# First full version of an edge-conditioned GNN layer: hand-synchronised five-engine pipeline with gathers, per-edge weight matrices and a windowed one-hot scatter

A Trainium2 kernel in raw Bass, reviewed for correctness before it was run.

## The reference

~~~python
import numpy as np
import jax
import jax.numpy as jnp
def _softmax(x, axis=-1):
    return jax.nn.softmax(x, axis=axis)
def _gelu(x):
    return jax.nn.gelu(x, approximate=True)
def _silu(x):
    return jax.nn.silu(x)
def _sigmoid(x):
    return jax.nn.sigmoid(x)
def _layernorm(x, axis=-1, eps=1e-05):
    m = jnp.mean(x, axis=axis, keepdims=True)
    v = jnp.var(x, axis=axis, keepdims=True)
    return (x - m) / jnp.sqrt(v + eps)
def _scatter_add(tgt, idx, src, axis=0):
    return tgt.at[idx].add(src)
def _segment_sum(src, seg, n):
    return jax.ops.segment_sum(src, seg, n)
kernel_name = 'mk_gnn_preln_d1_gnn_r32_d316df'
def setup_inputs(seed: int=0):
    np.random.seed(seed)
    _w = jnp.asarray
    def _rec_inputs():
        import jax
        import jax.numpy as jnp
        _gk = jax.random.key(seed)
        x = -0.0009044 + 1 * jax.random.normal(jax.random.fold_in(_gk, 1), (3125, 16), jnp.float32)
        src = jax.random.randint(jax.random.fold_in(_gk, 2), (100000,), 0, 3125, jnp.int32)
        dst = jnp.minimum((3125 * jax.random.uniform(jax.random.fold_in(_gk, 3), (100000,)) ** 2.0).astype(jnp.int32), 99999)
        _o = jnp.argsort(dst, stable=True)
        src = src[_o]
        dst = dst[_o]
        edge_attr_8 = 0.000398945 + 1.00003 * jax.random.normal(jax.random.fold_in(_gk, 11), (100000, 8), jnp.float32)
        return (x, src, dst, edge_attr_8)
    x, src, dst, edge_attr_8 = _rec_inputs()
    def _L0_gnn_setup():
        import jax, jax.numpy as jnp
        import numpy as np
        N_NODES = 3125
        N_EDGES = 25000
        IN_C = 16
        OUT_C = 16
        EDGE_DIM = 8
        HIDDEN = 64
        def _layernorm(h, w, b, eps=1e-05):
            mu = jnp.mean(h, axis=-1, keepdims=True)
            var = jnp.mean(jnp.square(h - mu), axis=-1, keepdims=True)
            return (h - mu) * jax.lax.rsqrt(var + eps) * w + b
        key = jax.random.key(seed)
        ks = jax.random.split(key, 12)
        x = jax.random.normal(ks[0], (N_NODES, IN_C), dtype=jnp.float32)
        edge_index = jax.random.randint(ks[1], (2, N_EDGES), 0, N_NODES, dtype=jnp.int64)
        edge_attr = jax.random.normal(ks[2], (N_EDGES, EDGE_DIM), dtype=jnp.float32)
        s1 = 1.0 / np.sqrt(EDGE_DIM)
        s2 = 1.0 / np.sqrt(HIDDEN)
        s3 = 1.0 / np.sqrt(IN_C)
        W1 = jax.random.uniform(ks[3], (EDGE_DIM, HIDDEN), jnp.float32, -s1, s1)
        b1 = jax.random.uniform(ks[4], (HIDDEN,), jnp.float32, -s1, s1)
        W2 = jax.random.uniform(ks[5], (HIDDEN, OUT_C * IN_C), jnp.float32, -s2, s2)
        b2 = jax.random.uniform(ks[6], (OUT_C * IN_C,), jnp.float32, -s2, s2)
        root = jax.random.uniform(ks[7], (IN_C, OUT_C), jnp.float32, -s3, s3)
        bias = jnp.zeros((OUT_C,), jnp.float32)
        ln_w = jnp.ones((OUT_C,), jnp.float32)
        ln_b = jnp.zeros((OUT_C,), jnp.float32)
        return {'x': x, 'edge_index': edge_index, 'edge_attr': edge_attr, 'W1': W1, 'b1': b1, 'W2': W2, 'b2': b2, 'root': root, 'bias': bias, 'ln_w': ln_w, 'ln_b': ln_b}
    _L0_gnn_all = _L0_gnn_setup()
    _L0_gnn_in = {k: v for k, v in _L0_gnn_all.items() if k in ('W1', 'b1', 'W2', 'b2', 'root', 'bias', 'ln_w', 'ln_b')}
    del _L0_gnn_all
    return {'x': x, 'src': src, 'dst': dst, 'edge_attr_8': edge_attr_8, 'L0_gnn_W1': _L0_gnn_in['W1'], 'L0_gnn_b1': _L0_gnn_in['b1'], 'L0_gnn_W2': _L0_gnn_in['W2'], 'L0_gnn_b2': _L0_gnn_in['b2'], 'L0_gnn_root': _L0_gnn_in['root'], 'L0_gnn_bias': _L0_gnn_in['bias'], 'L0_gnn_ln_w': _L0_gnn_in['ln_w'], 'L0_gnn_ln_b': _L0_gnn_in['ln_b']}
def reference(x, src, dst, edge_attr_8, L0_gnn_W1, L0_gnn_b1, L0_gnn_W2, L0_gnn_b2, L0_gnn_root, L0_gnn_bias, L0_gnn_ln_w, L0_gnn_ln_b):
    import jax
    import jax.numpy as jnp
    def _L0_gnn_ref(x, edge_index, edge_attr, W1, b1, W2, b2, root, bias, ln_w, ln_b):
        import jax, jax.numpy as jnp
        import numpy as np
        N_NODES = 3125
        N_EDGES = 25000
        IN_C = 16
        OUT_C = 16
        EDGE_DIM = 8
        HIDDEN = 64
        def _layernorm(h, w, b, eps=1e-05):
            mu = jnp.mean(h, axis=-1, keepdims=True)
            var = jnp.mean(jnp.square(h - mu), axis=-1, keepdims=True)
            return (h - mu) * jax.lax.rsqrt(var + eps) * w + b
        src = edge_index[0]
        dst = edge_index[1]
        h = jax.nn.silu(edge_attr @ W1 + b1)
        We = (h @ W2 + b2).reshape(-1, IN_C, OUT_C)
        msg = jnp.einsum('ei,eio->eo', x[src], We)
        summed = jax.ops.segment_sum(msg, dst, num_segments=N_NODES)
        cnt = jax.ops.segment_sum(jnp.ones_like(dst, dtype=x.dtype), dst, num_segments=N_NODES)
        aggr = summed / jnp.maximum(cnt, 1.0)[:, None]
        out = aggr + x @ root + bias
        out = _layernorm(out, ln_w, ln_b)
        return jax.nn.silu(out + x)
    edge_index = jnp.stack([src, dst])
    h = jnp.maximum(_layernorm(x, axis=-1), 0.0)
    x = x + _L0_gnn_ref(h, edge_index, edge_attr_8, L0_gnn_W1, L0_gnn_b1, L0_gnn_W2, L0_gnn_b2, L0_gnn_root, L0_gnn_bias, L0_gnn_ln_w, L0_gnn_ln_b)
    return x
_drawn_inputs = setup_inputs
def setup_inputs(seed=0):
    import zlib
    import numpy as np
    out = dict(_drawn_inputs(seed))
    spreads = {'L0_gnn_bias': (0.0, 0.1), 'L0_gnn_ln_w': (1.0, 0.2), 'L0_gnn_ln_b': (0.0, 0.1)}
    factors = {}
    for name, (base, spread) in spreads.items():
        noise = np.random.default_rng([zlib.crc32(name.encode()), seed]).standard_normal(out[name].shape)
        drawn = base * np.exp(spread * noise) if base else spread * noise
        out[name] = jnp.asarray(drawn.astype(out[name].dtype))
    for name, factor in factors.items():
        out[name] = (out[name] * factor).astype(out[name].dtype)
    return out
~~~

## The kernel

A first version; none has passed the check yet.

The kernel computes the pre-norm, the edge MLP, the per-edge 16x16 matrices, the message products, the mean aggregation over sorted destinations, the root term, the second norm and the residual in one launch. Edges go in 196 groups of 512. Loads and gathers use four buffers; the compute stages use two. Each group's range of 128-node windows is found on chip, and a one-hot matmul adds its messages and counts into one PSUM accumulator that stays resident for the whole run. All ordering is by explicit semaphores, with counting registers where trip counts are known only at run time.

~~~python
import concourse.bass as bass
from concourse import mybir
from contextlib import ExitStack
P = 128
N_NODES = 3125
N_EDGES = 100000
C = 16
ED = 8
HID = 64
TILES = 4
GE = TILES * P
NG = -(-N_EDGES // GE)
WINS = -(-N_NODES // P)
MC = C + 1
PAD_DST = WINS * P
BUFS = 4
EPS = 1e-5
def gnn_layer(nc, x, edge_t, edge_ix, dst_rows, w1, b1, w2e, root, rows, x_table, span_table, out):
    fp32, i32 = mybir.dt.float32, mybir.dt.int32
    ALU, ACT, AX = mybir.AluOpType, mybir.ActivationFunctionType, mybir.AxisListType
    ROWS2 = NG // 2
    FULL = N_NODES // P
    REST = N_NODES - FULL * P
    KC = P // C
    CH = -(-WINS // KC)
    with ExitStack() as ctx:
        def sb(name, shape, dt=fp32):
            return ctx.enter_context(nc.sbuf_tensor(name, shape, dt))
        def ps(name, shape):
            return ctx.enter_context(nc.psum_tensor(name, shape, fp32))
        def sem(name):
            return ctx.enter_context(nc.semaphore(name))
        x_in = sb("x_in", [P, WINS, C])
        xh = sb("xh", [P, WINS, C])
        sq = sb("sq", [P, WINS, C])
        cen = sb("cen", [P, WINS, C])
        root_part = sb("root_part", [P, WINS, C])
        stat = sb("stat", [P, 4, WINS])
        row_params = sb("row_params", [P, 3, C])
        ident = sb("ident", [P, P])
        root_diag = sb("root_diag", [P, P])
        xT = sb("xT", [P, CH, P])
        node_i = sb("node_i", [P, WINS * P], i32)
        node_f = sb("node_f", [P, WINS * P])
        dst_sb = sb("dst_sb", [ROWS2, 2, GE], i32)
        span_f = sb("span_f", [ROWS2, 2, 2], i32)
        span_w = sb("span_w", [ROWS2, 2, 2], i32)
        spans = sb("spans", [1, NG * 2], i32)
        w1_sb = sb("w1_sb", [ED, HID])
        b1_sb = sb("b1_sb", [HID, 1])
        w2_sb = sb("w2_sb", [HID + 1, C * C])
        ea = [sb(f"ea{i}", [ED, GE]) for i in range(BUFS)]
        ix = [sb(f"ix{i}", [P, 2 * TILES], i32) for i in range(BUFS)]
        xg = [sb(f"xg{i}", [P, TILES, C]) for i in range(BUFS)]
        hT = [sb(f"hT{i}", [HID + 1, GE]) for i in range(2)]
        prod = [sb(f"prod{i}", [P, TILES, C, C]) for i in range(2)]
        msg = [sb(f"msg{i}", [P, TILES, MC]) for i in range(2)]
        onehot = sb("onehot", [P, TILES, P])
        acc = ps("acc", [P, 512])
        hps = [ps(f"hps{i}", [P, 512]) for i in range(2)]
        we = [ps(f"we{i}", [P, TILES, C * C]) for i in range(2)]
        pT = ps("pT", [P, 512])
        s_x = sem("s_x")
        s_par = sem("s_par")
        s_w = sem("s_w")
        s_dst = sem("s_dst")
        s_ones = sem("s_ones")
        s_iota = sem("s_iota")
        s_id0 = sem("s_id0")
        s_id = sem("s_id")
        s_dz = sem("s_dz")
        s_diag = sem("s_diag")
        s_v = sem("s_v")
        s_var = sem("s_var")
        s_sd = sem("s_sd")
        s_xh = sem("s_xh")
        s_table = sem("s_table")
        s_xT = sem("s_xT")
        s_xTc = sem("s_xTc")
        s_root = sem("s_root")
        s_spanw = sem("s_spanw")
        s_spand = sem("s_spand")
        s_span = sem("s_span")
        s_ea = [sem(f"s_ea{i}") for i in range(BUFS)]
        s_ix = [sem(f"s_ix{i}") for i in range(BUFS)]
        s_gath = [sem(f"s_gath{i}") for i in range(BUFS)]
        s_hps = sem("s_hps")
        s_h = sem("s_h")
        s_we = sem("s_we")
        s_prod = sem("s_prod")
        s_msg = sem("s_msg")
        s_oh = sem("s_oh")
        s_scat = sem("s_scat")
        s_pre = sem("s_pre")
        s_act = sem("s_act")
        s_fin = sem("s_fin")
        s_out = sem("s_out")
        block = ctx.enter_context(nc.Block())
        def buf(n):
            return n % BUFS
        def rounds(n, b):
            return (n - b) // BUFS + 1
        def loop_groups(eng, step):
            for b in range(BUFS):
                step(b, b, b, False, 1)
            with eng.Fori(1, NG // BUFS - 1) as it:
                for b in range(BUFS):
                    step(it * BUFS + b, b, None, False, it + 1)
            for b in range(BUFS):
                step(NG - BUFS + b, b, None, b == BUFS - 1, NG // BUFS)
        @block.sync
        def _(sp):
            sp.dma_start(x_in[:, :, :], x.rearrange("(w p) c -> p w c", p=P)).then_inc(s_x, 16)
            sp.dma_start(row_params[:, :, :], rows).then_inc(s_par, 16)
            sp.dma_start(dst_sb[:, :, :], dst_rows.rearrange("(r h) e -> r h e", h=2)).then_inc(s_dst, 16)
            def load(n, b, early, last, k):
                if early is None:
                    sp.wait_ge(s_hps, n - BUFS + 1)
                sp.dma_start(ea[b][:, :], edge_t[bass.ds(n, 1), :, :].rearrange("a f e -> (a f) e")).then_inc(s_ea[b], 16)
                if early is None:
                    sp.wait_ge(s_prod, n - BUFS + 2)
                sp.dma_start(ix[b][:, :], edge_ix[bass.ds(n, 1), :, :].rearrange("a p t -> (a p) t")).then_inc(s_ix[b], 16)
            for b in range(BUFS):
                load(b, b, b, False, 1)
            sp.wait_ge(s_xh, 1)
            sp.dma_start(x_table.rearrange("(w p) c -> p w c", p=P), xh[:, :, :]).then_inc(s_table, 16)
            sp.wait_ge(s_spanw, 1)
            sp.dma_start(span_table.rearrange("(r k) -> r k", k=4), span_w[:, :, :].rearrange("r a b -> r (a b)")).then_inc(s_spand, 16)
            sp.wait_ge(s_spand, 16)
            sp.dma_start(spans[:, :], span_table.rearrange("(a k) -> a k", a=1)).then_inc(s_span, 16)
            with sp.Fori(1, NG // BUFS - 1) as it:
                for b in range(BUFS):
                    load(it * BUFS + b, b, None, False, it + 1)
            for b in range(BUFS):
                load(NG - BUFS + b, b, None, False, NG // BUFS)
            sp.wait_ge(s_table, 16)
            sp.wait_ge(s_fin, 1)
            sp.dma_start(out[0:FULL * P, :].rearrange("(w p) c -> p w c", p=P), cen[:, 0:FULL, :]).then_inc(s_out, 16)
            sp.dma_start(out[FULL * P:N_NODES, :], cen[0:REST, FULL, :]).then_inc(s_out, 16)
            sp.wait_ge(s_out, 32)
        @block.gpsimd
        def _(pool):
            nc.gpsimd.memset(ident[:, :], 0.0).then_inc(s_id0, 1)
            nc.gpsimd.memset(root_diag[:, :], 0.0).then_inc(s_dz, 1)
            pool.wait_ge(s_id0, 1)
            nc.gpsimd.affine_select(out=ident[:, :], in_=ident[:, :], compare_op=ALU.not_equal, fill=1.0,
                                    base=0, pattern=[[-1, P]], channel_multiplier=1).then_inc(s_id, 1)
            nc.gpsimd.iota(node_i[:, :], pattern=[[1, WINS * P]], base=0, channel_multiplier=0).then_inc(s_iota, 1)
            pool.wait_ge(s_table, 16)
            multiplied = pool.alloc_register("groups_multiplied")
            pool.reg_mov(multiplied, 1)
            def gather(n, b, early, last, k):
                if early is None and not isinstance(n, int):
                    so_far = pool.snap(multiplied, min_val=1, max_val=NG)
                    filled = pool.snap(16 * k)
                    pool.wait_ge(s_ix[b], filled)
                    pool.wait_ge(s_prod, so_far)
                    pool.reg_add(multiplied, multiplied, 1)
                else:
                    pool.wait_ge(s_ix[b], 16 * k)
                    if early is None:
                        pool.wait_ge(s_prod, n - BUFS + 1)
                for t in range(TILES):
                    pool.indirect_dma_start(
                        out=xg[b][:, t, :], out_offset=None, in_=x_table,
                        in_offset=bass.IndirectOffsetOnAxis(ap=ix[b][:, t:t + 1], axis=0)).then_inc(s_gath[b], 16)
            loop_groups(pool, gather)
        @block.scalar
        def _(act):
            act.dma_start(w1_sb[:, :], w1).then_inc(s_w, 16)
            act.dma_start(b1_sb[:, :], b1).then_inc(s_w, 16)
            act.dma_start(w2_sb[:, :], w2e).then_inc(s_w, 16)
            act.wait_ge(s_dz, 1)
            for k in range(KC):
                act.dma_start(root_diag[k * C:(k + 1) * C, k * C:(k + 1) * C], root).then_inc(s_diag, 16)
            act.wait_ge(s_var, 1)
            nc.scalar.activation(stat[:, 2, :], stat[:, 1, :], ACT.Sqrt).then_inc(s_sd, 1)
            act.wait_ge(s_w, 48)
            def silu(n, b, early, last, k):
                act.wait_ge(s_hps, n + 1)
                if early is None or early >= 2:
                    act.wait_ge(s_we, n - 1)
                nc.scalar.activation(hT[b % 2][0:HID, :], hps[b % 2][0:HID, :], ACT.Silu,
                                     bias=b1_sb[:, 0:1]).then_inc(s_h, 1)
            loop_groups(act, silu)
            act.wait_ge(s_var, 2)
            nc.scalar.activation(stat[:, 2, :], stat[:, 1, :], ACT.Sqrt).then_inc(s_sd, 1)
            act.wait_ge(s_pre, 1)
            nc.scalar.activation(sq[:, :, :], cen[:, :, :], ACT.Silu).then_inc(s_act, 1)
        @block.tensor
        def _(pe):
            pe.wait_ge(s_xh, 1)
            pe.wait_ge(s_id, 1)
            xh_flat = xh[:, :, :].rearrange("p w c -> p (w c)")
            for k in range(CH):
                cols = min(P, WINS * C - k * P)
                last = nc.tensor.transpose(pT[0:cols, k * P:(k + 1) * P], xh_flat[:, k * P:k * P + cols], ident[:, :])
            last.then_inc(s_xT, 1)
            pe.wait_ge(s_xTc, 1)
            pe.wait_ge(s_diag, 16 * KC)
            for k in range(CH):
                cols = min(P, WINS * C - k * P)
                last = nc.tensor.matmul(pT[:, k * P:k * P + cols], xT[0:cols, k, :], root_diag[0:cols, 0:cols],
                                        start=True, stop=True)
            last.then_inc(s_root, 1)
            def hidden(n, b, early, k):
                pe.wait_ge(s_ea[b], 16 * k)
                if early is None or early >= 2:
                    pe.wait_ge(s_h, n - 1)
                nc.tensor.matmul(hps[b % 2][0:HID, :], w1_sb[:, :], ea[b][:, :], start=True, stop=True).then_inc(s_hps, 1)
            def edge_matrices(n, b, early):
                pe.wait_ge(s_h, n + 1)
                if early is None or early >= 2:
                    pe.wait_ge(s_prod, n - 1)
                for t in range(TILES):
                    last = nc.tensor.matmul(we[b % 2][:, t, :], hT[b % 2][:, t * P:(t + 1) * P], w2_sb[:, :],
                                            start=True, stop=True)
                last.then_inc(s_we, 1)
            def scatter(n, b):
                lo = pe.value_load(spans[0:1, bass.ds(2 * n, 1)], min_val=0, max_val=WINS - 1)
                hi = pe.value_load(spans[0:1, bass.ds(2 * n + 1, 1)], min_val=0, max_val=WINS - 1)
                if isinstance(n, int):
                    pe.wait_ge(s_msg, n + 1)
                else:
                    pe.wait_ge(s_msg, pe.snap(messages, min_val=BUFS, max_val=NG))
                    pe.reg_add(messages, messages, 1)
                with pe.Fori(lo, hi + 1) as w:
                    pe.reg_add(done, done, 1)
                    pe.wait_ge(s_oh, pe.snap(done, min_val=1, max_val=NG * WINS))
                    for t in range(TILES):
                        last = nc.tensor.matmul(acc[:, bass.ds(w * MC, MC)], onehot[:, t, :], msg[b % 2][:, t, :],
                                                start=False, stop=False, skip_group_check=True)
                    last.then_inc(s_scat, 1)
            pe.wait_ge(s_w, 48)
            pe.wait_ge(s_ones, 3)
            pe.wait_ge(s_span, 16)
            done = pe.alloc_register("windows_done")
            pe.reg_mov(done, 0)
            messages = pe.alloc_register("message_groups")
            pe.reg_mov(messages, BUFS)
            hidden(0, 0, 0, 1)
            def step(n, b, early, last, k):
                if not last:
                    nb = (b + 1) % BUFS
                    hidden(n + 1, nb, None if early is None or early == BUFS - 1 else early + 1,
                           k + 1 if nb == 0 else k)
                edge_matrices(n, b, early)
                if early != 0:
                    scatter(n - 1, (b - 1) % BUFS)
            loop_groups(pe, step)
            scatter(NG - 1, BUFS - 1)
        @block.vector
        def _(dve):
            chain = [0]
            def link(ins):
                chain[0] += 1
                ins.then_inc(s_v, 1)
                dve.wait_ge(s_v, chain[0])
            def wide(ap, k=C):
                return ap.rearrange("p (w a) -> p w a", a=1).to_broadcast([P, WINS, k])
            def norm(dst, src, sd_at):
                link(nc.vector.tensor_reduce(stat[:, 0, :], src, axis=AX.X, op=ALU.add))
                link(nc.vector.tensor_scalar(stat[:, 3, :], stat[:, 0, :], 1.0 / C, None, ALU.mult))
                link(nc.vector.tensor_tensor(dst, src, wide(stat[:, 3, :]), ALU.subtract))
                link(nc.vector.tensor_tensor(sq[:, :, :], dst, dst, ALU.mult))
                link(nc.vector.tensor_reduce(stat[:, 0, :], sq[:, :, :], axis=AX.X, op=ALU.add))
                nc.vector.tensor_scalar(stat[:, 1, :], stat[:, 0, :], 1.0 / C, EPS, ALU.mult, ALU.add).then_inc(s_var, 1)
                dve.wait_ge(s_sd, sd_at)
                link(nc.vector.reciprocal(stat[:, 3, :], stat[:, 2, :]))
                link(nc.vector.tensor_tensor(dst, dst, wide(stat[:, 3, :]), ALU.mult))
            dve.wait_ge(s_x, 16)
            norm(cen[:, :, :], x_in[:, :, :], 1)
            nc.vector.tensor_scalar(xh[:, :, :], cen[:, :, :], 0.0, None, ALU.max).then_inc(s_xh, 1)
            dve.wait_ge(s_dst, 16)
            nc.vector.tensor_reduce(span_f[:, :, 0], dst_sb[:, :, :], axis=AX.X, op=ALU.min)
            link(nc.vector.tensor_reduce(span_f[:, :, 1], dst_sb[:, :, :], axis=AX.X, op=ALU.max))
            link(nc.vector.tensor_scalar(span_f[:, :, :], span_f[:, :, :], float(N_NODES - 1), None, ALU.min))
            nc.vector.tensor_scalar(span_w[:, :, :], span_f[:, :, :], 7, None, ALU.arith_shift_right).then_inc(s_spanw, 1)
            nc.vector.memset(acc[:, :], 0.0).then_inc(s_ones, 1)
            for i in range(2):
                nc.vector.memset(msg[i][:, :, C:MC], 1.0)
                nc.vector.memset(hT[i][HID:HID + 1, :], 1.0).then_inc(s_ones, 1)
            dve.wait_ge(s_iota, 1)
            link(nc.vector.tensor_copy(node_f[:, :], node_i[:, :]))
            dve.wait_ge(s_xT, 1)
            full = (WINS * C) // P
            nc.vector.tensor_copy(xT[:, 0:full, :], pT[:, 0:full * P].rearrange("p (k n) -> p k n", n=P))
            rest = WINS * C - full * P
            nc.vector.tensor_copy(xT[0:rest, full, :], pT[0:rest, full * P:(full + 1) * P]).then_inc(s_xTc, 1)
            dve.wait_ge(s_root, 1)
            dve.wait_ge(s_par, 16)
            def param(k):
                return row_params[:, k:k + 1, :].to_broadcast([P, WINS, C])
            link(nc.vector.tensor_tensor(root_part[:, :, :], pT[:, 0:WINS * C].rearrange("p (w c) -> p w c", c=C),
                                         param(0), ALU.add))
            dve.wait_ge(s_span, 16)
            made = dve.alloc_register("windows_made")
            dve.reg_mov(made, 0)
            def step(n, b, early, last, k):
                lo = dve.value_load(spans[0:1, bass.ds(2 * n, 1)], min_val=0, max_val=WINS - 1)
                hi = dve.value_load(spans[0:1, bass.ds(2 * n + 1, 1)], min_val=0, max_val=WINS - 1)
                dve.wait_ge(s_gath[b], 16 * TILES * k)
                dve.wait_ge(s_we, n + 1)
                xs = xg[b][:, :, :].rearrange("p t (a c) -> p t a c", a=1).to_broadcast([P, TILES, C, C])
                nc.vector.tensor_tensor(prod[b % 2][:, :, :, :], we[b % 2][:, :, :].rearrange("p t (o i) -> p t o i", i=C),
                                        xs, ALU.mult).then_inc(s_prod, 1)
                dve.wait_ge(s_prod, n + 1)
                nc.vector.tensor_reduce(msg[b % 2][:, :, 0:C], prod[b % 2][:, :, :, :], axis=AX.X, op=ALU.add).then_inc(s_msg, 1)
                with dve.Fori(lo, hi + 1) as w:
                    dve.wait_ge(s_scat, dve.snap(made, min_val=0, max_val=NG * WINS))
                    for t in range(TILES):
                        oh = nc.vector.tensor_scalar(onehot[:, t, :], node_f[:, bass.ds(w * P, P)],
                                                     ix[b][:, TILES + t:TILES + t + 1], None, ALU.is_equal)
                    oh.then_inc(s_oh, 1)
                    dve.reg_add(made, made, 1)
            loop_groups(dve, step)
            dve.wait_ge(s_scat, dve.snap(made, min_val=0, max_val=NG * WINS))
            sums = acc[:, 0:WINS * MC].rearrange("p (w c) -> p w c", c=MC)
            link(nc.vector.tensor_scalar(stat[:, 0, :], sums[:, :, C], 1.0, None, ALU.max))
            link(nc.vector.reciprocal(stat[:, 3, :], stat[:, 0, :]))
            link(nc.vector.tensor_tensor(cen[:, :, :], sums[:, :, 0:C], wide(stat[:, 3, :]), ALU.mult))
            link(nc.vector.tensor_tensor(root_part[:, :, :], cen[:, :, :], root_part[:, :, :], ALU.add))
            norm(cen[:, :, :], root_part[:, :, :], 2)
            link(nc.vector.tensor_tensor(cen[:, :, :], cen[:, :, :], param(1), ALU.mult))
            link(nc.vector.tensor_tensor(cen[:, :, :], cen[:, :, :], param(2), ALU.add))
            nc.vector.tensor_tensor(cen[:, :, :], cen[:, :, :], xh[:, :, :], ALU.add).then_inc(s_pre, 1)
            dve.wait_ge(s_act, 1)
            nc.vector.tensor_tensor(cen[:, :, :], sq[:, :, :], x_in[:, :, :], ALU.add).then_inc(s_fin, 1)
def kernel(x, src, dst, edge_attr_8, L0_gnn_W1, L0_gnn_b1, L0_gnn_W2, L0_gnn_b2, L0_gnn_root, L0_gnn_bias,
           L0_gnn_ln_w, L0_gnn_ln_b):
    import numpy as np
    import concourse.bacc as bacc
    from concourse.bass_utils import run_bass_kernel_spmd as run
    pad = NG * GE - N_EDGES
    src_p = np.pad(np.asarray(src), (0, pad)).reshape(NG, TILES, P)
    dst_p = np.pad(np.asarray(dst), (0, pad), constant_values=PAD_DST).reshape(NG, TILES, P)
    ea_p = np.pad(np.asarray(edge_attr_8), ((0, pad), (0, 0))).reshape(NG, GE, ED)
    w2e = np.concatenate([np.asarray(L0_gnn_W2), np.asarray(L0_gnn_b2)[None, :]], 0).reshape(HID + 1, C, C)
    arrays = {
        "x": np.pad(np.asarray(x), ((0, WINS * P - N_NODES), (0, 0))),
        "edge_t": ea_p.transpose(0, 2, 1),
        "edge_ix": np.concatenate([src_p, dst_p], 1).transpose(0, 2, 1),
        "dst_rows": dst_p.reshape(NG, GE),
        "w1": np.asarray(L0_gnn_W1),
        "b1": np.asarray(L0_gnn_b1)[:, None],
        "w2e": w2e.transpose(0, 2, 1).reshape(HID + 1, C * C),
        "root": np.asarray(L0_gnn_root),
        "rows": np.broadcast_to(np.stack([np.asarray(L0_gnn_bias), np.asarray(L0_gnn_ln_w), np.asarray(L0_gnn_ln_b)]),
                                (P, 3, C)),
    }
    arrays = {k: np.ascontiguousarray(v) for k, v in arrays.items()}
    nc = bacc.Bacc("TRN2", target_bir_lowering=False, num_devices=1)
    aps = [nc.dram_tensor(k, v.shape, mybir.dt.from_np(v.dtype), kind="ExternalInput").ap() for k, v in arrays.items()]
    x_table = nc.dram_tensor("x_table", (WINS * P, C), mybir.dt.float32, kind="Internal").ap()
    span_table = nc.dram_tensor("span_table", (NG * 2,), mybir.dt.int32, kind="Internal").ap()
    out = nc.dram_tensor("out", (N_NODES, C), mybir.dt.float32, kind="ExternalOutput").ap()
    gnn_layer(nc, *aps, x_table, span_table, out)
    return run(nc, [arrays], core_ids=[0]).results[0]["out"]
~~~

## The check

The check is the build for the chip, then a run in the instruction-level simulator with its race detector on. The run must end, and the outputs must be finite and agree with the reference within bounds. The ways it can end:

A. it passes
B. a data race: two accesses to the same memory (SBUF, PSUM or DRAM) that nothing orders, a PSUM bank conflict among them
C. a semaphore race: a wait that different increments can meet, or an increment or clear that is not ordered with a wait and can change what the wait sees
D. deadlock or hang: instructions wait on each other for ever, whether the build finds the cycle, the simulator stops, or the run times out
E. NaN or inf turns up in an output or on the way
F. wrong values: finite, but they differ from the reference by more than the check allows
G. a read of memory that was never written or still holds another tile's data, or an access out of bounds
H. the build refuses the kernel: no space, an operand or instruction that the hardware rules do not allow, or a check of the builder such as low-precision accumulation
I. the chip stops the program with an error

## The review, before the run

**Sizes.** NG = 196 = 49·4, WINS = 25, MC = 17. `acc` takes 1 bank, `hps` 2, `we` 2·2 and `pT` 1, which is exactly 8. `acc` uses 425 of 512 columns. Each `we[:, t, :]` is 1 KiB and stays inside one bank. SBUF comes to roughly 66 KiB per partition.

**Trip counts.** `Fori(1, NG // BUFS - 1)` covers groups 4..191, and the head and tail cover 0..3 and 192..195. The round number k is 1, then `it + 1`, then 49. `hidden` runs one group ahead and raises k only when `nb == 0`, so group 4 waits for 32 on `s_ea[0]` and group 192 for 784.

**Reuse of buffers.**
- `ea`: `s_hps >= n-3` means the matmul of group n-4 has read it.
- `ix`: `s_prod >= n - BUFS + 2` means the product of n-3 is done. On VectorE that product follows the one-hots of n-4, and the product of n-4 already waited for the gathers that read `ix`.
- `xg`: `multiplied` is 1 at n = 4 and rises by one, so it equals n-3. The tail uses `n - BUFS + 1`, which agrees.
- `hps`: `s_h >= n-1`. `hT`: `s_we >= n-1`. `we`: `s_prod >= n-1`. Each proves that the user two groups back has finished.
- `msg` has no direct wait. The first one-hot of step n-1 waits for every scatter through n-2, so the reduction of step n is safe.
- `onehot` is a single buffer. VectorE waits `s_scat >= made` and TensorE waits `s_oh >= done`, counting 0,1,2… against 1,2,3….

**Deadlock.** TensorE issues `edge_matrices(n)` before `scatter(n - 1)`. If group n-1 spans two windows, VectorE stops before its second one-hot until TensorE reaches that scatter. By then TensorE needs only the product of n-2 and the silu of n, and SP needs at most the product of n-3. All are behind VectorE, so there is no cycle. `messages` starts at 4, for the scatter of group 3 at n = 4, and ends the loop at 191; constants continue at 192.

**Shared semaphores.** `s_w` (48), `s_diag` (128), `s_out` (32) and `s_gath` (64 per round) are waited on only at full totals. The next round of gathers starts after the previous one was consumed.

**PSUM bits.** `acc` is set to zero and every scatter has `start=False` over all 128 partitions. Adding onto zero and overwriting agree, as the Trainium skill's PSUM page allows for trn2. No other matmul uses that bank. Windows never hit stay zero, and the count is clamped to 1.

**Indices.** Padding has dst 3200, clamped to 3124 for the span, so window 24 is the highest; 3200 matches no entry of `node_f`. `span_w` flattens to (2r+h)·2+b, as `value_load` expects. `w2e` is ordered (o, i), and `xs` broadcasts over o. The block diagonal of `root` gives columns (w, o), and all 400 columns of `pT` are written before they are read.

**Same-engine hazards.** The dependent VectorE chains use `link`. The first span reduction has no increment, but the second, later in the same queue, does and is waited on. `stat[:, 2, :]` is guarded both ways by `s_var` and `s_sd`.

**Numerics.** Everything is fp32. Padded node rows give variance 0 plus EPS. The second norm, the affine, the added `xh` and the final `x_in` match the reference.

**Least trust.** The int32 pointer scalar `ix[b][:, TILES + t:TILES + t + 1]` is compared with fp32 `node_f`. The skill's page on DVE scalar operands says it is converted to fp32 on load, and values up to 3200 are exact; a stricter builder could refuse it. Next come the int32 min/max reductions and the shift. After them, `node_f[:, bass.ds(w * P, P)]` fits exactly only if the builder takes w ≤ 24. Last is register pressure from unrolled nested loops, which the allocator should handle because the live ranges are short.

No ordering or counting fault survives the trace.

A 64%, B 7%, C 4%, D 5%, E 1%, F 5%, G 2%, H 11%, I 1%

Forecast: A.

## The result

The version passed the check.

## Why

The only evidence is the pass itself. No earlier try and no run with a part left out is shown, so every slip below is reasoned from the code (not run).

**The index buffer.** `ix[b]` holds gather indices and destination ids, so its last reader in group n-4 is the one-hot loop, which comes after that group's product. SP waits with `sp.wait_ge(s_prod, n - BUFS + 2)`, that is, until the product of n-3 is done. On VectorE that product stands behind the one-hots of n-4. The gather's form, `n - BUFS + 1`, is enough for `xg`, which only the product reads. On `ix` it would let new ids land while the one-hots of n-4 still read the old ones.

**Counts known only at run time.** The number of windows per group comes from `spans`, so both engines count in registers. VectorE waits for `s_scat` at 0, 1, 2… and adds afterwards. TensorE adds first and waits for `s_oh` at 1, 2, 3…. Both load `lo` and `hi` from the same words, so they make the same number of trips. With sorted destinations that is at most 196 + 24 = 220 windows. Had TensorE added after its wait, it could have multiplied a one-hot not yet written.

**The message buffer.** `msg` has no wait of its own. The first one-hot of step n-1 waits for all scatters through n-2, which read the half that step n writes. This route needs at least one window per group. Here `Fori(lo, hi + 1)` always runs.

**Order on TensorE.** `edge_matrices(n, b, early)` stands before `scatter(n - 1, (b - 1) % BUFS)`. VectorE may meanwhile be held at a second one-hot of group n-1. TensorE then needs the product of n-2, and the loads it needs wait at most for the product of n-3. VectorE has passed both, so the scatter is reached.

**The resident accumulator.** `nc.vector.memset(acc[:, :], 0.0)` precedes every scatter through `pe.wait_ge(s_ones, 3)`. All scatters use `start=False`. On trn2 a seed of zero is right whether the written-bits are set or clear. `start=True` on each group's first scatter would have overwritten the sums that earlier groups left in that window, and would have cleared the bits of the whole bank.

**Padding.** The last group has 160 real edges and 352 with destination 3200. The clamp to `float(N_NODES - 1)` keeps the top window at 3124 >> 7 = 24. Without it, 3200 >> 7 = 25 breaks the declared `max_val` and runs past `node_f`. The unclamped 3200 in `ix` equals no node number from 0 to 3199, so the one-hot row of a padded edge is all zeros and its message adds nothing.

**Integer shift.** `span_f` is an int32 tile despite its name, and the shift by 7 is an instruction of its own. The page on DVE scalar operands cited in the review lists logical shifts as exact on raw bits; what this arithmetic shift would do with a float tile is not shown, and the int32 tiles keep the question from arising.

**Operands.** The pass shows that the builder accepts the int32 pointer scalar against fp32 `node_f`, and that the compare is right in the simulator. Node numbers up to 3200 are exact in fp32.

The evidence does not show which waits are redundant, nor how large the output error is inside the bounds.

## On a chip

Nothing shown ran on a chip, so real timing and the real activation tables for `ACT.Silu` and `ACT.Sqrt` are untested there. The skill's ScalarE page gives Sqrt a generation budget of 65536 ULP and reports 58 ULP measured on [1,2); whether the final error stays within the check's bounds on silicon is open.

## The review in hindsight

The forecast was right. Its most telling step was separating the readers of each rotating buffer. The review saw that `ix` is also read by the one-hots, and that the product of n-3 stands behind the one-hots of n-4. It also found the indirect order on `msg` and walked the TensorE sequence against VectorE held between two windows.

The places it trusted least were the int32 pointer scalar, the int32 reductions and shift, the dynamic slice of `node_f`, and register pressure. The build and the run accepted all of them.

There are three small flaws. "Padded node rows give variance 0 plus EPS" is true of the first norm only. In the second, those rows hold the bias, so their variance need not be zero; they stay finite and are never stored. "Ends the loop at 191" is the last value waited for, while the register then holds 192. The argument for `msg` also leaves unsaid that its route through the one-hots rests on every group opening at least one window, which `Fori(lo, hi + 1)` always does here.

## What to carry to other kernels

When a rotating buffer has two readers at different stages, check that its reuse wait proves both done. A wait on the later reader covers the earlier one if something orders the two, as the product's wait on `s_gath` does here; `ix` then needs one product more than `xg`. When trip counts are read at run time, check that both engines load the same bounds, that each counter starts and steps on the right side of its wait, and that a zero-trip loop cannot remove an order another buffer relies on. For an accumulator that stays in PSUM over a whole run, check the zero seed and that no matmul with a start flag touches its bank.
